# A change to a kernel

A Trainium2 kernel in raw Bass. Each change is traced through the code before it is run; then its result is given, and at the end why.

## The inputs

From the reference program:

~~~python
kernel_name = 'mk_lm_tower_d2_tok_ids1024_r4_1f61da'
~~~

The reference program's inputs, by name, type and shape:

~~~text
x: int32 [8, 256]
L0_tok_head_weight_proj: float32 [256, 256]
L0_tok_head_weight: float32 [256, 5002]
L0_tok_tail_weight_proj_0: float32 [256, 64]
L0_tok_tail_weight_0: float32 [64, 15000]
L0_tok_tail_weight_proj_1: float32 [256, 16]
L0_tok_tail_weight_1: float32 [16, 30000]
L0_attn_Wq: float32 [4, 256, 256]
L0_attn_bq: float32 [4, 256]
L0_attn_Wk: float32 [4, 256, 256]
L0_attn_bk: float32 [4, 256]
L0_attn_Wv: float32 [4, 256, 256]
L0_attn_bv: float32 [4, 256]
L0_attn_Wo: float32 [4, 256, 256]
L0_attn_bo: float32 [4, 256]
L0_attn_ln1_s: float32 [4, 256]
L0_attn_ln1_b: float32 [4, 256]
L0_attn_W1: float32 [4, 256, 1024]
L0_attn_b1: float32 [4, 1024]
L0_attn_W2: float32 [4, 1024, 256]
L0_attn_b2: float32 [4, 256]
L0_attn_ln2_s: float32 [4, 256]
L0_attn_ln2_b: float32 [4, 256]
L0_ffn_Ws1: float32 [256, 128]
L0_ffn_Ws2: float32 [128, 256]
L0_ffn_W1: float32 [8, 256, 128]
L0_ffn_W2: float32 [8, 128, 256]
L0_ffn_Wr: float32 [256, 8]
L1_attn_Wq: float32 [16, 16, 16]
L1_attn_Wp: float32 [256, 256]
L1_attn_bp: float32 [256]
L1_ffn_gate_weight: float32 [64, 256]
L1_ffn_e_bias: float32 [64]
L1_ffn_w1: float32 [64, 128, 256]
L1_ffn_w2: float32 [64, 256, 128]
L1_ffn_w3: float32 [64, 128, 256]
L1_ffn_shared_gate: float32 [256, 256]
L1_ffn_shared_up: float32 [256, 256]
L1_ffn_shared_down: float32 [256, 256]
~~~

## The kernel

This version passes the check below. Parts that the changes do not touch are left out, as marked.

~~~python
import numpy as np
import concourse.bass as bass
from concourse import mybir
from contextlib import ExitStack
F32 = mybir.dt.float32
BF16 = mybir.dt.bfloat16
I32 = mybir.dt.int32
U32 = mybir.dt.uint32
ALU = mybir.AluOpType
ACT = mybir.ActivationFunctionType
AX = mybir.AxisListType
P = 128
T = 2048
D = 256
KD = D // P
NT = T // P
CH = 512
NC = T // CH
TPC = CH // P
SEQ = 256
# ... lines 21 to 23 left out
EW = sum(EMB)
# ... lines 25 to 34 left out
    def __init__(self, eng, sem, base=0):
        self.eng, self.sem, self.base, self.n = eng, sem, base, 0
# ... lines 37 to 40 left out
def make_identity(nc, ident, made, eng):
    eng.memset(ident[:, :], 0.0).then_inc(made, 1)
    eng.wait_ge(made, 1)
    eng.affine_select(out=ident[:, :], in_=ident[:, :], compare_op=ALU.not_equal, fill=1.0,
                      base=0, pattern=[[-1, P]], channel_multiplier=1).then_inc(made, 1)
# ... lines 46 to 49 left out
        last = dve.bn_stats(stats[:, j, :], src[:, j, :])
# ... lines 51 to 53 left out
        last = dve.bn_aggr(mv[:, j, :], stats[:, j, :])
# ... lines 55 to 58 left out
        last = dve.tensor_scalar(dst[:, j, :], src[:, j, :], mv[:, j, 0:1], rstd[:, j:j + 1],
                                 ALU.subtract, ALU.mult)
    return last
def embed_phase(nc, ctx0, g, a):
    ctx = ExitStack()
    with nc.cleanup_on_exit(), ctx:
        def sb(name, shape, dt=F32):
            return ctx.enter_context(nc.sbuf_tensor(name, shape, dt))
        def pb(name, shape, dt=F32):
            return ctx.enter_context(nc.psum_tensor(name, shape, dt))
        def sem(name):
            return nc.alloc_semaphore(name)
        ids = sb("e_ids", [P, NT], I32)
        idx = sb("e_idx", [P, 3, NT], I32)
        rows = sb("e_rows", [P, NT, EW])
        proj = sb("e_proj", [P, 3, D])
        rowsT = sb("e_rowsT", [P, 2, 3, P])
        stats = sb("e_stats", [P, TPC, 6])
# ... lines 77 to 92 left out
        s_y = sem("e_projected")
        s_h = sem("e_h_ready")
# ... lines 95 to 103 left out
        ident, h, XT = g["ident"], g["h"], g["XT"]
# ... lines 105 to 211 left out
        last = dve.bn_aggr(mv[:, t, :], stats[:, t, :])
# ... lines 213 to 221 left out
ITEMS = BLOCKS * NC
RING = 4
PER_STEP = 3 * KD + KF + KD + KD
# ... lines 225 to 235 left out
def blocks_phase(nc, ctx0, g, a):
    ctx = ExitStack()
    with nc.cleanup_on_exit(), ctx:
        def sb(name, shape, dt=F32):
            return ctx.enter_context(nc.sbuf_tensor(name, shape, dt))
        def pb(name, shape, dt=F32):
            return ctx.enter_context(nc.psum_tensor(name, shape, dt))
        def sem(name):
            return nc.alloc_semaphore(name)
        ident, XT = g["ident"], g["XT"]
# ... lines 246 to 273 left out
        stats = sb("b_stats", [P, TPC, 6])
# ... lines 275 to 282 left out
        pR = [pb(f"b_pR{i}", [P, CH]) for i in range(KD)]
# ... lines 284 to 296 left out
        s_h = sem("b_h_ready")
# ... lines 298 to 342 left out
        def _(pe):
            def body(s, l):
# ... lines 345 to 347 left out
                at = NC * PER_STEP * l
# ... lines 349 to 427 left out
        def _(act):
# ... lines 429 to 431 left out
            def body(s, l):
# ... lines 433 to 435 left out
                at = NC * PER_STEP * l
# ... lines 437 to 511 left out
        def _(pool):
# ... lines 513 to 524 left out
            ROWS, SUMS = SLOTS // ITEMS, T // ITEMS
# ... lines 526 to 534 left out
        def _(dve):
# ... lines 536 to 538 left out
            def body(s, l):
# ... lines 540 to 604 left out
def shared0_phase(nc, ctx0, g, a):
    ctx = ExitStack()
    with ctx:
        def sb(name, shape, dt=F32):
            return ctx.enter_context(nc.sbuf_tensor(name, shape, dt))
        def pb(name, shape, dt=F32):
            return ctx.enter_context(nc.psum_tensor(name, shape, dt))
        def sem(name):
            return ctx.enter_context(nc.semaphore(name))
        ident, h, XT, prob = g["ident"], g["h"], g["XT"], g["prob"]
# ... lines 615 to 617 left out
        stats = sb("f_stats", [P, NT, 6])
# ... lines 619 to 633 left out
        pR = [pb(f"f_pR{i}", [P, CH]) for i in range(KD)]
        pL = pb("f_pL", [P, 512])
        pH = pb("f_pH", [P, CH])
        pD = pb("f_pD", [P, TPC, D])
        s_w = sem("f_weights_loaded")
        s_mh = sem("f_mhalf_made")
        s_n = sem("f_rows_natural")
        s_nr = sem("f_rows_added")
# ... lines 642 to 657 left out
        s_c = sem("f_count_done")
# ... lines 659 to 665 left out
        def _(pe):
# ... lines 667 to 701 left out
            pe.matmul(pL[:, 0:1], g["ones"][:, :], most[:, :], start=True, stop=True).then_inc(s_c, 1)
        @block.scalar
        def _(act):
# ... lines 705 to 710 left out
            for c in range(NC):
# ... lines 712 to 714 left out
                act.activation(relu[:, :], pH[:, :], ACT.Relu).then_inc(s_re, 1)
# ... lines 716 to 726 left out
        def _(dve):
            chain = Chain(dve, s_dve)
            for c in range(NC):
                hc = h[:, c * TPC:(c + 1) * TPC, :]
                dve.wait_ge(s_n, c + 1)
                dve.tensor_tensor(hc, hc, (pN, pD)[c % 2][:, :, :], ALU.add).then_inc(s_nr, 1)
                dve.wait_ge(s_nr, c + 1)
# ... lines 734 to 737 left out
            for c in range(NC):
# ... lines 739 to 758 left out
                dve.tensor_tensor(hc, hc, pD[:, :, :], ALU.add).then_inc(s_ha, 1)
            dve.wait_ge(s_lr, NC)
            dve.tensor_reduce(most[:, :], prob[:, :, :], AX.XY, ALU.max).then_inc(s_mo, 1)
            dve.wait_ge(s_c, 1)
# ... lines 763 to 765 left out
def routed0_phase(nc, ctx0, g, a):
    ctx = ExitStack()
    with ctx:
        def sb(name, shape, dt=F32):
            return ctx.enter_context(nc.sbuf_tensor(name, shape, dt))
        def sem(name):
            return ctx.enter_context(nc.semaphore(name))
# ... lines 773 to 778 left out
        pH = ctx.enter_context(nc.psum_tensor("r_pH", [P, CH], F32))
        pD = ctx.enter_context(nc.psum_tensor("r_pD", [P, TPC, D], F32))
        s_w = sem("r_weights_loaded")
# ... lines 782 to 789 left out
        def _(sp):
            any_routed = sp.value_load(flag[0:1, 0:1], min_val=0, max_val=P)
            with sp.If(any_routed > 0):
                with sp.Fori(0, EXPERTS0) as e:
                    sp.wait_ge(s_d, NC * e + 1)
                    sp.dma_start(w1[:, :, :], a["w1r"][bass.ds(e, 1), :, :].rearrange("e (k p) n -> p (e k) n", p=P)).then_inc(s_w, 16)
                    sp.dma_start(w2[:, :], a["w2r"][bass.ds(e, 1), :, :].rearrange("e p n -> p (e n)")).then_inc(s_w, 16)
                sp.nop()
        @block.tensor
        def _(pe):
            any_routed = pe.value_load(flag[0:1, 0:1], min_val=0, max_val=P)
            with pe.If(any_routed > 0):
                pe.sem_inc(s_d, 1)
                with pe.Fori(0, EXPERTS0) as e:
                    pe.wait_ge(s_w, 32 * e + 32)
                    for c in range(NC):
                        for k in range(KD):
                            last = pe.matmul(pH[:, :], w1[:, k, :], XT[:, k, c * CH:(c + 1) * CH], start=(k == 0), stop=(k == KD - 1))
# ... lines 808 to 815 left out
        def _(act):
            any_routed = act.value_load(flag[0:1, 0:1], min_val=0, max_val=P)
            with act.If(any_routed > 0):
                with act.Fori(0, EXPERTS0) as e:
                    for c in range(NC):
                        act.wait_ge(s_h1, NC * e + c + 1)
                        act.activation(relu[:, :], pH[:, :], ACT.Relu).then_inc(s_re, 1)
                act.nop()
        @block.vector
        def _(dve):
            any_routed = dve.value_load(flag[0:1, 0:1], min_val=0, max_val=P)
            with dve.If(any_routed > 0):
                dve.sem_inc(s_ha, 1)
                with dve.Fori(0, EXPERTS0) as e:
                    dve.tensor_copy(pe_col[:, :], prob[:, :, bass.ds(e, 1)]).then_inc(s_pr, 1)
                    dve.wait_ge(s_pr, e + 1)
                    for c in range(NC):
                        dve.wait_ge(s_re, NC * e + c + 1)
                        dve.tensor_tensor(act2[:, :], relu[:, :], relu[:, :], ALU.mult).then_inc(s_sq, 1)
                        dve.wait_ge(s_d, NC * e + c + 2)
                        for j in range(TPC):
                            t = c * TPC + j
                            last = dve.scalar_tensor_tensor(h[:, t, :], pD[:, j, :], pe_col[:, t:t + 1], h[:, t, :],
                                                            ALU.mult, ALU.add)
                        last.then_inc(s_ha, 1)
                        dve.wait_ge(s_ha, NC * e + c + 2)
                dve.nop()
HEADS = 16
# ... lines 844 to 850 stand in the diff
ERING = 2 * QUAD
def queries_phase(nc, ctx0, g, a):
    ctx = ExitStack()
    with ctx:
        def sb(name, shape, dt=F32):
            return ctx.enter_context(nc.sbuf_tensor(name, shape, dt))
        def pb(name, shape, dt=F32):
            return ctx.enter_context(nc.psum_tensor(name, shape, dt))
        def sem(name):
            return ctx.enter_context(nc.semaphore(name))
        ident, h, qn = g["ident"], g["h"], g["qn"]
        wq = sb("q_wq", [P, 2, KD, P])
        stats = sb("q_stats", [P, NT, 6])
# ... lines 864 to 867 left out
        xn = sb("q_xn", [P, 2, TPC, D])
        xT = sb("q_xT", [P, 2, KD, CH])
        part = sb("q_part", [P, 2, SPLIT, KD, CH], BF16)
        rest = sb("q_rest", [P, KD, CH])
        pR = [pb(f"q_pR{i}", [P, CH]) for i in range(KD)]
        pQ = [pb(f"q_pQ{i}", [P, CH]) for i in range(KD)]
        pN = [pb(f"q_pN{i}", [P, 2, D]) for i in range(2)]
        s_w = sem("q_weights_loaded")
        s_c = sem("q_constants_made")
# ... lines 877 to 892 left out
        def _(sp):
            sp.dma_start(wq[:, :, :, :], a["wq1"].rearrange("i k p n -> p i k n")).then_inc(s_w, 16)
            for c in range(NC):
                sp.wait_ge(s_p3, c + 1)
                for i in range(SPLIT):
                    for k in range(KD):
                        sp.dma_start(g["qparts"][c * CH // SEQ:(c + 1) * CH // SEQ, k, i, :, :].rearrange("s p t -> p s t"),
                                     part[:, c % 2, i, k, :].rearrange("p (s t) -> p s t", t=SEQ)).then_inc(s_st[c % 2], 16)
            for i in range(2):
                sp.wait_ge(s_st[i], 16 * SPLIT * KD * NC // 2)
        @block.gpsimd
        def _(pool):
            pool.memset(mhalf[:, :], -0.5).then_inc(s_c, 1)
# ... lines 906 to 918 stand in the diff
            def xn_transposed(c):
                pe.wait_ge(s_xn, c + 1)
                if c:
                    pe.wait_ge(s_x, c)
                to_columns(pe, pR, xn[:, c % 2, :, :], ident).then_inc(s_r, 1)
            xn_transposed(0)
            for c in range(NC):
                pe.wait_ge(s_x, c + 1)
                if c:
                    pe.wait_ge(s_r1, c)
                for k in range(KD):
                    last = pe.matmul(pQ[k][:, :], wq[:, 0, k, :], xT[:, c % 2, k, :], start=True, stop=True)
                last.then_inc(s_q, 1)
# ... lines 932 to 941 left out
        def _(act):
            def x_copied(c):
# ... lines 944 to 946 left out
                for k in range(KD):
                    last = act.activation(xT[:, c % 2, k, :], pR[k][:, :], ACT.Copy)
                last.then_inc(s_x, 1)
            x_copied(0)
            for c in range(NC):
                act.wait_ge(s_q, c + 1)
                if c >= 2:
                    act.wait_ge(s_st[c % 2], 16 * SPLIT * KD * (c // 2))
# ... lines 955 to 958 left out
                act.activation(part[:, c % 2, 1, :, :], rest[:, :, :], ACT.Copy).then_inc(s_p2, 1)
# ... lines 960 to 962 left out
        def _(dve):
            chain = Chain(dve, s_dve)
            dve.tensor_copy(g["ident_b"][:, :], ident[:, :]).then_inc(s_dve, 1)
            chain.n += 1
            for t in range(NT):
                last = dve.bn_stats(stats[:, t, :], h[:, t, :])
            rows_scaled = normaliser(dve, chain, last, h, stats, mv, veps, 1e-5, s_ve, s_rs, rstd)
            rows_scaled(0, xn[:, 0, :, :]).then_inc(s_xn, 1)
            for c in range(NC):
# ... lines 972 to 978 left out
                for k in range(KD):
                    last = dve.tensor_tensor(rest[:, k, :], pQ[k][:, :], part[:, c % 2, 0, k, :], ALU.subtract)
                last.then_inc(s_r1, 1)
                dve.wait_ge(s_n, c + 1)
                for i in range(2):
                    last = dve.tensor_copy(qn[:, c * TPC + 2 * i:c * TPC + 2 * i + 2, :, :],
                                           pN[i][:, :, :].rearrange("p a (h d) -> p a h d", d=DH))
                last.then_inc(s_ne, 1)
                dve.wait_ge(s_p2, c + 1)
                dve.wait_ge(s_r1, c + 1)
                dve.tensor_tensor(part[:, c % 2, 2, :, :], rest[:, :, :], part[:, c % 2, 1, :, :], ALU.subtract).then_inc(s_p3, 1)
            dve.wait_ge(s_ne, NC)
def attention_phase(nc, ctx0, g, a):
    ctx = ExitStack()
    with ctx:
        def sb(name, shape, dt=F32):
            return ctx.enter_context(nc.sbuf_tensor(name, shape, dt))
        def pb(name, shape, dt=F32):
# ... lines 997 to 1015 stand in the diff
        y = sb("a_y", [P, NTS, D])
        yT = sb("a_yT", [P, KD, SEQ])
# ... lines 1018 to 1026 stand in the diff
        s_pk = [sem(f"a_packs{i}_loaded") for i in range(PACKS)]
        s_qs = sem("a_qs_ready")
        s_s = sem("a_scores_done")
        s_m = sem("a_max_ready")
        s_nr = sem("a_max_parts_ready")
        s_sp = sem("a_max_rest_ready")
        s_nt = sem("a_max_transposed")
        s_nte = sem("a_maxT_ready")
        s_b = sem("a_shifted_done")
        s_e = sem("a_exp_ready")
        s_o = sem("a_heads_done")
        s_ot = sem("a_quad_copied")
        s_r = sem("a_quad_transposed")
        s_rr = sem("a_sums_inverted")
        s_y = sem("a_y_ready")
        s_yt = sem("a_y_transposed")
# ... lines 1043 to 1078 stand in the diff
                for j in range(NTS):
                    last = pool.tensor_copy(qs[:, n % PACKS, j, :, 0:DH], qn[:, NTS * n + j, :, :])
# ... lines 1081 to 1119 stand in the diff
                    for part in range(QUAD):
                        hd = k * QUAD + part
# ... lines 1122 to 1222 stand in the diff
                dve.tensor_tensor(nrest[:, :, :], nmax[:, :, :], npart[:, :, 0:HEADS], ALU.subtract).then_inc(s_sp, 1)
                dve.wait_ge(s_sp, n + 1)
                dve.tensor_copy(npart[:, :, HEADS:2 * HEADS], nrest[:, :, :]).then_inc(s_nr, 1)
# ... lines 1226 to 1279 stand in the diff
CAP = 256
NG = 8
TG = 4
EPG = NEXP // NG
ROUTE_SCALE = 2.5
SLOTS = NEXP * CAP
XW = D + 1 + NEXP
SPE = CAP // P
KSTEP = 2
KSTEPS = TOPK // KSTEP
KS = 2
HID = 128
def router_phase(nc, ctx0, g, a):
    ctx = ExitStack()
    with ctx:
        def sb(name, shape, dt=F32):
            return ctx.enter_context(nc.sbuf_tensor(name, shape, dt))
        def pb(name, shape, dt=F32):
            return ctx.enter_context(nc.psum_tensor(name, shape, dt))
        def sem(name):
            return ctx.enter_context(nc.semaphore(name))
        ident, h, ones_b, before, xT = (g[n] for n in ("ident", "h", "ones_b", "before", "XT"))
# ... lines 1302 to 1304 left out
        sdown = sb("m_sdown", [P, KS, D])
# ... lines 1306 to 1337 left out
        slot = sb("m_slot", [P, TPC, NEXP])
# ... lines 1339 to 1349 left out
        pR = [pb(f"m_pR{i}", [P, CH]) for i in range(KD)]
# ... lines 1351 to 1353 left out
        pA = [pb(f"m_pA{i}", [P, CH]) for i in range(2 * KS)]
        s_w = sem("m_weights_loaded")
        s_c = sem("m_constants_made")
# ... lines 1357 to 1366 left out
        s_m = sem("m_mask_ready")
        s_p = sem("m_ranks_done")
# ... lines 1369 to 1378 left out
        s_h = sem("m_h_added")
        block = ctx.enter_context(nc.Block())
        @block.sync
        def _(sp):
            sp.dma_start(gate[:, :, :], a["gate"].rearrange("(k p) n -> p k n", p=P)).then_inc(s_w, 16)
            sp.dma_start(ebias[:, :], a["ebias"].rearrange("(o n) -> o n", o=1).to_broadcast([P, NEXP])).then_inc(s_w, 16)
            sp.dma_start(sgate[:, :, :], a["sgate"].rearrange("(k p) n -> p k n", p=P)).then_inc(s_w, 16)
            sp.dma_start(sup[:, :, :], a["sup"].rearrange("(k p) n -> p k n", p=P)).then_inc(s_w, 16)
            sp.dma_start(sdown[:, :, :], a["sdown"].rearrange("(k p) n -> p k n", p=P)).then_inc(s_w, 16)
            for l in range(NC):
                sp.wait_ge(s_h, l + 1)
# ... lines 1390 to 1393 left out
        def _(pool):
            pool.memset(mhalf[:, :], -0.5).then_inc(s_c, 1)
            pool.memset(ones_b[:, :], 1.0).then_inc(s_c, 1)
            pool.memset(before[:, :], 1.0).then_inc(s_c, 1)
            pool.memset(lower[:, :, :], 1.0).then_inc(s_c, 1)
            pool.wait_ge(s_c, 4)
            pool.affine_select(out=before[:, :], in_=before[:, :], compare_op=ALU.is_gt, fill=0.0, base=0,
                               pattern=[[1, P]], channel_multiplier=-1).then_inc(s_c, 1)
            pool.affine_select(out=lower[:, :, :], in_=lower[:, :, :], compare_op=ALU.is_gt, fill=0.0, base=0,
                               pattern=[[1, NG], [-1, NG]], channel_multiplier=0).then_inc(s_c, 1)
            pool.iota(first_i[:, :], [[CAP, NEXP]], base=1, channel_multiplier=0).then_inc(s_c, 1)
            pool.iota(tok_i[:, :], [[P, NT]], base=0, channel_multiplier=1).then_inc(s_c, 1)
# ... lines 1406 to 1503 left out
        def _(dve):
# ... lines 1505 to 1581 left out
            def shared_added(l):
                dve.wait_ge(s_d, l + 1)
                for i in range(2):
                    rows = h[:, l * TPC + 2 * i:l * TPC + 2 * i + 2, :]
# ... lines 1586 to 1615 left out
RINGX = 4
# ... lines 1617 to 1628 left out
def experts_phase(nc, ctx0, g, a):
    ctx = ExitStack()
    with ctx:
        def sb(name, shape, dt=F32):
            return ctx.enter_context(nc.sbuf_tensor(name, shape, dt))
        def pb(name, shape, dt=F32):
            return ctx.enter_context(nc.psum_tensor(name, shape, dt))
        def sem(name):
            return ctx.enter_context(nc.semaphore(name))
        ident, taken, ones_b, before = g["ident"], g["taken"], g["ones_b"], g["before"]
# ... lines 1639 to 1648 left out
        sel = sb("x_sel", [P, P])
        count = sb("x_count", [1, 1])
# ... lines 1651 to 1653 left out
        both = sb("x_both", [1, 1])
# ... lines 1655 to 1657 left out
        rows = sb("x_rows", [P, RINGX, SPE, XW])
# ... lines 1659 to 1670 left out
        s_c = sem("x_chosen_counted")
# ... lines 1672 to 1680 left out
        s_o = sem("x_sums_joined")
# ... lines 1682 to 1688 left out
        s_y = sem("x_down_done")
# ... lines 1690 to 1695 left out
        def _(sp):
            chosen = load_chosen(sp)
            def load(i, u, used=None):
                e = sp.value_load(erow[0:1, 0, u], min_val=0, max_val=NEXP - 1)
                at = sp.value_load(erow[0:1, 1, u], min_val=0, max_val=NEXP)
# ... lines 1701 to 1727 left out
        def _(pool):
            pool.iota(unit_i[:, :], [[1, P]], base=0, channel_multiplier=0).then_inc(s_i, 1)
            pool.iota(expert_i[:, :], [[0, P]], base=0, channel_multiplier=1).then_inc(s_i, 1)
# ... lines 1731 to 1739 left out
            def body(s, l):
                if 2 <= s:
                    e = s - 2
                    pool.wait_ge(s_ye, RINGX * l + e + 3)
                    pool.wait_ge(s_ad[e % 2], 32 * (RINGX // 2 * l + e // 2) + 64)
                    pool.sem_inc(s_turn, 1)
                    for i in range(SPE):
                        pool.indirect_dma_start(
                            sums[e % 2][:, :], bass.IndirectOffsetOnAxis(ap=home[:, e % RINGX, i:i + 1].bitcast(U32), axis=0),
                            ye[:, e % RINGX, i, :], None, bounds_check=T + CAP - 1, oob_is_err=True,
                            compute_op=ALU.add).then_inc(s_ad[e % 2], 16)
            expert_steps(pool, chosen, body)
            pool.wait_ge(s_end, 1)
            JOIN = 4
            for i in range(JOIN):
                part = slice(i * T // JOIN, (i + 1) * T // JOIN)
                pool.dma_start(g["out"][part, :], g["odd"][part, :], accum_op=ALU.add, max_dma_last_dim=8192).then_inc(s_o, 16)
            pool.wait_ge(s_o, 16 * JOIN)
        @block.tensor
        def _(pe):
            pe.matmul(pX[0][:, 0:P], taken[:, :], ones_b[:, :], start=True, stop=True).then_inc(s_c, 1)
# ... lines 1761 to 1768 left out
            def body(s, l):
                i0 = RINGX * l
                pe.wait_ge(s_rw[s % RINGX], 16 * (l + s // RINGX + 1))
                for i in range(SPE):
                    for k in range(KD):
                        last = pe.transpose(pX[s % 2][:, k * CAP + i * P:k * CAP + (i + 1) * P],
                                            rows[:, s % RINGX, i, k * P:(k + 1) * P], ident[:, :])
                last.then_inc(s_t, 1)
                if 1 <= s:
                    e = s - 1
                    pe.wait_ge(s_wt[e % RINGX], 16 * (l + e // RINGX + 1))
                    pe.wait_ge(s_xt, i0 + e + 1)
                    for u in range(2):
                        for k in range(KD):
                            o = (u * KD + k) * HID
                            last = pe.matmul(pU[e % 2][:, u, :], wt[:, e % RINGX, o:o + HID],
                                             rowsT[:, e % RINGX, k * CAP:(k + 1) * CAP], start=(k == 0), stop=(k == KD - 1))
                    last.then_inc(s_u, 1)
                if 2 <= s:
                    e = s - 2
                    pe.wait_ge(s_hd, i0 + e + 1)
                    pe.wait_ge(s_ye, i0 + e + 1)
                    for i in range(SPE):
                        last = pe.matmul(pY[e % 2][:, i, :], hid[:, e % RINGX, i * P:(i + 1) * P],
                                         wt[:, e % RINGX, 2 * KD * HID:], start=True, stop=True)
                    last.then_inc(s_y, 1)
            expert_steps(pe, chosen, body)
        @block.scalar
        def _(act):
            def body(s, l):
                i0 = RINGX * l
                act.wait_ge(s_t, i0 + s + 1)
                act.activation(rowsT[:, s % RINGX, :], pX[s % 2][:, :], ACT.Copy).then_inc(s_xt, 1)
                if 1 <= s:
                    e = s - 1
                    act.wait_ge(s_u, i0 + e + 1)
                    act.activation(sg[:, e % RINGX, :], pU[e % 2][:, 0, :], ACT.Sigmoid).then_inc(s_sg, 1)
                if 2 <= s:
                    e = s - 2
                    act.wait_ge(s_y, i0 + e + 1)
                    act.wait_ge(s_ad[e % 2], 32 * (RINGX // 2 * l + e // 2) + 32)
                    for i in range(SPE):
                        last = act.activation(ye[:, e % RINGX, i, :], pY[e % 2][:, i, :], ACT.Copy, scale=share[:, e % RINGX, i:i + 1])
                    last.then_inc(s_ye, 1)
# ... lines 1813 to 1817 left out
        def _(dve):
# ... lines 1819 to 1823 left out
            dve.wait_ge(s_c, 1)
# ... lines 1825 to 1827 left out
            dve.tensor_copy(count[:, :], pX[1][0:1, P:P + 1])
            link(dve.tensor_copy(place[:, :], pX[1][:, 0:1]))
            dve.scalar_tensor_tensor(sel[:, :], unit[:, :], place[:, :], chosen[:, :], ALU.is_equal, ALU.mult).then_inc(s_se, 1)
            link(dve.tensor_scalar(below[:, :, :].rearrange("o g h -> o (g h)"), unit[0:1, 0:NEXP:RINGX // 2], count[:, :], None,
                                   ALU.is_lt))
            link(dve.tensor_reduce(groups[:, :], below[:, :, :].rearrange("o g h -> o h g"), AX.X, ALU.add))
            dve.tensor_copy(counts[:, 0:1], count[:, :])
            dve.tensor_scalar(counts[:, 1:3], groups[:, :], 1.0, 16.0, ALU.add, ALU.mult)
            link(dve.tensor_tensor(both[:, :], groups[:, 0:1], groups[:, 1:2], ALU.add))
            dve.tensor_scalar(counts[:, 3:4], groups[:, 0:1], 16.0, None, ALU.mult)
            dve.tensor_scalar(counts[:, 4:5], both[:, :], 32.0, 64.0, ALU.mult, ALU.add)
            dve.wait_ge(s_lt, 1)
            dve.tensor_copy(erow[:, 0, :], pU[0][0:1, 1, 0:P])
            link(dve.tensor_scalar(erow[:, 1, :], pU[0][0:1, 1, P:2 * P], float(NEXP), None, ALU.add))
            dve.sem_inc(s_tb, 1)
            n_chosen = load_chosen(dve)
            def addressed(s, l):
                e = dve.value_load(erow[0:1, 0, bass.ds(RINGX * l + s, 1)], min_val=0, max_val=NEXP - 1)
                dve.wait_ge(s_rw[s % RINGX], 16 * (l + s // RINGX + 1))
                dve.wait_ge(s_ad[s % 2], 32 * (RINGX // 2 * l + s // 2) + 32)
                dve.tensor_copy(home[:, s % RINGX, :], rows[:, s % RINGX, :, D])
                dve.tensor_copy(share[:, s % RINGX, :], rows[:, s % RINGX, :, bass.ds(e + D + 1, 1)].rearrange("p i o -> p (i o)")).then_inc(s_hm, 1)
            def body(s, l):
                addressed(s, l)
                if 1 <= s:
                    e = s - 1
                    n = RINGX * l + e + 1
                    dve.wait_ge(s_sg, n)
                    dve.tensor_tensor(sgg[:, e % RINGX, :], sg[:, e % RINGX, :], pU[e % 2][:, 0, :], ALU.mult).then_inc(s_g1, 1)
                    dve.wait_ge(s_g1, n)
                    dve.tensor_tensor(hid[:, e % RINGX, :], sgg[:, e % RINGX, :], pU[e % 2][:, 1, :], ALU.mult).then_inc(s_hd, 1)
            expert_steps(dve, n_chosen, body)
# ... lines 1860 to 1866 stand in the diff
    g["taken"] = ctx.enter_context(nc.sbuf_tensor("taken", [P, P], BF16))
    g["ones_b"] = ctx.enter_context(nc.sbuf_tensor("ones_b", [P, P], BF16))
    g["before"] = ctx.enter_context(nc.sbuf_tensor("before", [P, P], BF16))
def build(nc, a, out):
    ctx = ExitStack()
    with ctx:
        g = {}
        g["ident"] = ctx.enter_context(nc.sbuf_tensor("ident", [P, P], F32))
        g["ones"] = ctx.enter_context(nc.sbuf_tensor("ones", [P, P], F32))
        g["h"] = ctx.enter_context(nc.sbuf_tensor("h", [P, NT, D], F32))
        g["XT"] = ctx.enter_context(nc.sbuf_tensor("XT", [P, KD, T], F32))
        g["prob"] = ctx.enter_context(nc.sbuf_tensor("prob", [P, NT, EXPERTS0], F32))
        g["routed"] = ctx.enter_context(nc.sbuf_tensor("routed", [P, 1], I32))
        g["qparts"] = nc.dram_tensor("qparts", (SEQS, KD, SPLIT, P, SEQ), BF16, kind="Internal").ap()
        g["xe"] = nc.dram_tensor("xe", (SLOTS + CAP, XW), F32, kind="Internal").ap()
        g["odd"] = nc.dram_tensor("odd", (T + CAP, D), F32, kind="Internal").ap()
        g["out"] = out
        g["carrier"] = ctx.enter_context(nc.sbuf_tensor("carrier", [P, 1], F32))
        g["junk"] = ctx.enter_context(nc.sbuf_tensor("junk", [P, 4, SEQ], F32))
# ... lines 1886 to 1894 left out
def kernel(**inputs):
# ... lines 1896 to 1906 left out
    for hd in range(P // DH):
        rows = slice(hd * DH, (hd + 1) * DH)
# ... lines 1909 to 1936 left out
~~~

## The check

Each version is built for the chip and then run in the instruction-level simulator with its race detector on. The run must end, and the outputs must be finite and agree with the reference within bounds. A version can fail by a data race, a semaphore race, a deadlock, NaN or inf, wrong values, a read of memory that it has not written, or a refusal by the build. The simulator fills memory that was never written with NaN and refuses most reads of bytes that still belong to an earlier tile.

## Change 1, to the kernel above

~~~diff
--- before.py
+++ after.py
@@ -844,7 +844,8 @@
 DH = 16
 SEQS = T // SEQ
 SPLIT = 3
-PAIRS = ((0, 3), (1, 3), (2, 2))
+PAIRS = ((0, 3), (1, 2), (2, 1))
+ROWS = DH * sum(n for _, n in PAIRS)
 QUAD = 4
 HW = P // QUAD
 PACKS = 3
@@ -906,13 +907,6 @@
             pool.wait_ge(s_c, 1)
             pool.wait_ge(s_ve, 1)
             pool.tensor_tensor(rstd[:, :], veps[:, :], mhalf[:, :], ALU.pow).then_inc(s_rs, 1)
-            sel = g["sel"]
-            pool.memset(sel[:, :, :], 0.0).then_inc(s_c, 1)
-            for i in range(SPLIT):
-                pool.wait_ge(s_c, 2 + i)
-                pool.affine_select(out=sel[:, :, :], in_=sel[:, :, :], compare_op=ALU.not_equal, fill=1.0,
-                                   base=-HEADS * i, pattern=[[-1, HEADS], [0, P]], channel_multiplier=1).then_inc(s_c, 1)
-            pool.wait_ge(s_c, 2 + SPLIT)
         @block.tensor
         def _(pe):
             pe.wait_ge(s_w, 16)
@@ -997,19 +991,19 @@
             return ctx.enter_context(nc.psum_tensor(name, shape, dt))
         def sem(name):
             return ctx.enter_context(nc.semaphore(name))
-        ident, h, qn, sel = g["ident"], g["h"], g["qn"], g["sel"]
+        ident, h, qn = g["ident"], g["h"], g["qn"]
         NTS = SEQ // P
+        AHEAD, ONES = 8, 4
         QUADS = HEADS // QUAD
         wp = sb("a_wp", [P, KD, D])
-        bp = sb("a_bp", [1, D])
-        one = sb("a_one", [1, P])
+        bp = sb("a_bp", [P, D])
         left = sb("a_left", [P, PACKS, HEADS, SEQ], BF16)
         right = sb("a_right", [P, PACKS, HEADS, SEQ], BF16)
         qs = sb("a_qs", [P, PACKS, NTS, HEADS, HW])
         nmax = sb("a_nmax", [P, NTS, HEADS])
         nrest = sb("a_nrest", [P, NTS, HEADS])
         npart = sb("a_npart", [P, NTS, P], BF16)
-        nT = sb("a_nT", [P, PACKS, SEQ], BF16)
+        nT = sb("a_nT", [SPLIT * HEADS, PACKS, SEQ], BF16)
         ET = sb("a_ET", [P, ERING, NTS, SEQ])
         OT = sb("a_OT", [P, 2, SEQ])
         rrec = sb("a_rrec", [P, QUADS, NTS, QUAD])
@@ -1018,9 +1012,10 @@
         pA = [pb(f"a_pA{i}", [P, NTS, SEQ]) for i in range(2)]
         pB = [pb(f"a_pB{i}", [P, NTS, SEQ]) for i in range(2)]
         pO = [pb(f"a_pO{i}", [P, SEQ]) for i in range(2)]
-        pR = pb("a_pR", [P, NTS, P])
+        pRM = pb("a_pRM", [P, 2, NTS, P])
+        pR = pRM[:, 0, :, :]
         pC = pb("a_pC", [P, KD, SEQ])
-        pM = pC[:, 0, :].bitcast(BF16)[:, 0:SEQ]
+        pM = pRM[:, 1, :, :].rearrange("p t q -> p (t q)").bitcast(BF16)[:, 0:SEQ]
         pH = pC[:, :, :].rearrange("p k t -> p (k t)").rearrange("p (n d) -> p n d", d=D)
         s_w = sem("a_weights_loaded")
         s_one = sem("a_constants_made")
@@ -1043,36 +1038,59 @@
         s_yte = sem("a_yT_ready")
         s_p = sem("a_projected")
         s_h = sem("a_h_added")
+        s_bp = sem("a_bias_loaded")
+        s_hb = sem("a_bias_added")
+        s_sf = [sem(f"a_shift{i}_landed") for i in range(PACKS)]
         block = ctx.enter_context(nc.Block())
-        def sequences(eng, body):
-            body(0, 0)
-            with eng.Fori(0, (SEQS - 2) // PACKS) as l:
-                for i in range(1, PACKS + 1):
-                    body(i, l)
-            body(SEQS - 1, 0)
+        def maxima_by(step):
+            if step < 0:
+                return HEADS
+            return min(SEQS * HEADS, HEADS + min(step + 1 + AHEAD, (3 * (step + 1) + 1) // 2))
+        def maxima_at(step):
+            return range(maxima_by(step - 1), maxima_by(step))
+        def turned_at(n):
+            return next(u for u in range(SEQS * HEADS) if maxima_by(u) >= HEADS * (n + 1)) + 2
+        turns = {turned_at(n): n for n in range(1, SEQS)}
         @block.sync
         def _(sp):
             sp.dma_start(wp[:, :, :], a["wp"].rearrange("(k p) n -> p k n", p=P)).then_inc(s_w, 16)
-            sp.dma_start(bp[:, :], a["bp"].rearrange("(o n) -> o n", o=1)).then_inc(s_w, 16)
-            for n in range(SEQS):
+            sp.dma_start(bp[:, :], a["bp"].rearrange("(o n) -> o n", o=1).to_broadcast([P, D])).then_inc(s_bp, 16)
+            def operands(n):
                 if n >= PACKS:
                     sp.wait_ge(s_b, HEADS * (n - PACKS + 1))
+                at = 0
                 for part, count in PAIRS:
-                    at = slice(part * SPLIT * DH, (part * SPLIT + count) * DH)
+                    here = slice(at, at + count * DH)
+                    at += count * DH
                     for k in range(KD):
                         hd = slice(k * (HEADS // KD), (k + 1) * (HEADS // KD))
-                        sp.dma_start(right[at, n % PACKS, hd, :].rearrange("r h t -> r (h t)"),
+                        sp.dma_start(right[here, n % PACKS, hd, :].rearrange("r h t -> r (h t)"),
                                      g["qparts"][n, k, 0:count].rearrange("s (r h) t -> r s (h t)", r=DH))\
                             .then_inc(s_pk[n % PACKS], 16)
-                        sp.dma_start(left[at, n % PACKS, hd, :].rearrange("r h t -> r (h t)"),
+                        sp.dma_start(left[here, n % PACKS, hd, :].rearrange("r h t -> r (h t)"),
                                      g["qparts"][n, k, part].rearrange("(r h) t -> r (h t)", r=DH).unsqueeze(1)
                                      .to_broadcast([DH, count, HEADS // KD * SEQ])).then_inc(s_pk[n % PACKS], 16)
+            def shift(n):
+                sp.wait_ge(s_nte, n + 1)
+                if n >= PACKS:
+                    sp.wait_ge(s_b, HEADS * (n - PACKS + 1))
+                sp.dma_start(right[ROWS:ROWS + SPLIT, n % PACKS, :, :], nT[:, n % PACKS, :]).then_inc(s_sf[n % PACKS], 16)
+            for n in range(PACKS):
+                operands(n)
+            sp.wait_ge(s_one, ONES)
+            for n in range(SEQS):
+                shift(n)
+                if 1 <= n and n + PACKS - 1 < SEQS:
+                    operands(n + PACKS - 1)
         @block.gpsimd
         def _(pool):
-            pool.memset(one[:, :], 1.0).then_inc(s_one, 1)
             pool.memset(npart[:, :, :], 0.0).then_inc(s_one, 1)
             pool.memset(qs[:, :, :, :, DH:DH + 1], 1.0).then_inc(s_one, 1)
             pool.memset(qs[:, :, :, :, DH + 1:], 0.0).then_inc(s_one, 1)
+            pool.wait_ge(s_bp, 16)
+            for n in range(SEQS):
+                rows = h[:, NTS * n:NTS * (n + 1), :]
+                pool.tensor_tensor(rows, rows, bp[:, :].unsqueeze(1).to_broadcast([P, NTS, D]), ALU.add).then_inc(s_hb, 1)
             for n in range(SEQS):
                 if n >= PACKS:
                     pool.wait_ge(s_o, QUADS * (n - PACKS + 1))
@@ -1081,39 +1099,39 @@
                 last.then_inc(s_qs, 1)
         @block.tensor
         def _(pe):
-            pe.wait_ge(s_one, 4)
-            pe.wait_ge(s_w, 32)
-            def maxima(i, l, hd):
-                slot, n = i % PACKS, HEADS * (PACKS * l + i) + hd
+            pe.wait_ge(s_one, ONES)
+            pe.wait_ge(s_w, 16)
+            def maxima(m):
+                n, hd = divmod(m, HEADS)
+                slot = n % PACKS
                 if hd == 0:
-                    pe.wait_ge(s_pk[slot], 16 * 2 * KD * len(PAIRS) * (l + i // PACKS + 1))
-                if i or hd >= 2:
-                    pe.wait_ge(s_m, n - 1)
+                    pe.wait_ge(s_pk[slot], 16 * 2 * KD * len(PAIRS) * (n // PACKS + 1))
+                if m >= 2:
+                    pe.wait_ge(s_m, m - 1)
                 for nt in range(NTS):
-                    last = pe.matmul(pA[hd % 2][:, nt, :], left[:, slot, hd, nt * P:(nt + 1) * P], right[:, slot, hd, :],
+                    last = pe.matmul(pA[hd % 2][:, nt, :], left[0:ROWS, slot, hd, nt * P:(nt + 1) * P], right[0:ROWS, slot, hd, :],
                                      start=True, stop=True)
                 last.then_inc(s_s, 1)
-            def maxima_transposed(i, l):
-                pe.wait_ge(s_nr, 3 * (PACKS * l + i) + 3)
-                if i >= 2:
-                    pe.wait_ge(s_h, PACKS * l + i - 1)
+            def maxima_transposed(n):
+                pe.wait_ge(s_nr, 3 * n + 3)
+                if n:
+                    pe.wait_ge(s_nte, n)
                 for nt in range(NTS):
                     last = pe.transpose(pM[:, nt * P:(nt + 1) * P], npart[:, nt, :], g["ident_b"][:, :])
                 last.then_inc(s_nt, 1)
-            def shifted(i, l, hd):
-                slot, n = i % PACKS, HEADS * (PACKS * l + i) + hd
+            def shifted(n, hd):
+                slot = n % PACKS
                 if hd == 0:
-                    pe.wait_ge(s_nte, PACKS * l + i + 1)
-                pe.wait_ge(s_e, n + 1)
+                    pe.wait_ge(s_sf[slot], 16 * (n // PACKS + 1))
+                pe.wait_ge(s_e, HEADS * n + hd + 1)
                 for mt in range(NTS):
-                    pe.matmul(pB[hd % 2][:, mt, :], left[:, slot, hd, mt * P:(mt + 1) * P], right[:, slot, hd, :],
-                              start=True, stop=False)
-                    last = pe.matmul(pB[hd % 2][:, mt, :], sel[:, hd, :], nT[:, slot, :], start=False, stop=True)
+                    last = pe.matmul(pB[hd % 2][:, mt, :], left[0:ROWS + SPLIT, slot, hd, mt * P:(mt + 1) * P], right[0:ROWS + SPLIT, slot, hd, :],
+                                     start=True, stop=True)
                 last.then_inc(s_b, 1)
-            def values(i, l, k):
-                n, slot = QUADS * (PACKS * l + i) + k, i % PACKS
+            def values(i, k):
+                n, slot = QUADS * i + k, i % PACKS
                 if k == 0:
-                    pe.wait_ge(s_qs, PACKS * l + i + 1)
+                    pe.wait_ge(s_qs, i + 1)
                 pe.wait_ge(s_ot, n + 1)
                 pe.wait_ge(s_e, QUAD * (n + 1) + 2)
                 for mt in range(NTS):
@@ -1122,101 +1140,100 @@
                         last = pe.matmul(pO[k % 2][part * HW:(part + 1) * HW, :], qs[:, slot, mt, hd, :],
                                          ET[:, hd % ERING, mt, :], start=(mt == 0), stop=(mt == NTS - 1))
                 last.then_inc(s_o, 1)
-            def quad_transposed(i, l, k):
-                n = QUADS * (PACKS * l + i) + k
+            def quad_transposed(i, k):
+                n = QUADS * i + k
                 pe.wait_ge(s_ot, n + 3)
                 pe.wait_ge(s_y, n + 1)
                 for nt in range(NTS):
                     last = pe.transpose(pR[:, nt, :], OT[:, k % 2, nt * P:(nt + 1) * P], ident[:, :])
                 last.then_inc(s_r, 1)
-            def y_transposed(i, l):
-                pe.wait_ge(s_y, QUADS * (PACKS * l + i + 1) + 1)
-                pe.wait_ge(s_nte, min(i + 2, SEQS) if isinstance(l, int) else PACKS * l + i + 2)
+            def y_transposed(i):
+                pe.wait_ge(s_y, QUADS * (i + 1) + 1)
+                if i:
+                    pe.wait_ge(s_h, i)
                 for nt in range(NTS):
                     for k in range(KD):
                         last = pe.transpose(pC[:, k, nt * P:(nt + 1) * P], y[:, nt, k * P:(k + 1) * P], ident[:, :])
                 last.then_inc(s_yt, 1)
-            def project(i, l):
-                pe.wait_ge(s_yte, PACKS * l + i + 1)
+            def project(i):
+                pe.wait_ge(s_yte, i + 1)
                 for nt in range(NTS):
                     for k in range(KD):
-                        pe.matmul(pH[:, nt, :], yT[:, k, nt * P:(nt + 1) * P], wp[:, k, :], start=(k == 0), stop=False)
-                    last = pe.matmul(pH[:, nt, :], one[:, :], bp[:, :], start=False, stop=True)
+                        last = pe.matmul(pH[:, nt, :], yT[:, k, nt * P:(nt + 1) * P], wp[:, k, :], start=(k == 0), stop=(k == KD - 1))
                 last.then_inc(s_p, 1)
-            def body(i, l):
+            for m in range(HEADS):
+                maxima(m)
+            maxima_transposed(0)
+            for i in range(SEQS):
                 for hd in range(HEADS):
-                    if i < SEQS - 1 and hd < HEADS - 1:
-                        if hd == 0:
-                            maxima(i + 1, l, 0)
-                        maxima(i + 1, l, hd + 1)
-                    shifted(i, l, hd)
+                    u = HEADS * i + hd
+                    if u in turns:
+                        maxima_transposed(turns[u])
+                    for m in maxima_at(u):
+                        maxima(m)
+                    shifted(i, hd)
                     if hd in (7, 11, 15):
-                        values(i, l, hd // QUAD - 1)
+                        values(i, hd // QUAD - 1)
                     if i and hd == 3:
-                        values(i - 1, l, QUADS - 1)
+                        values(i - 1, QUADS - 1)
                     if hd in (9, 13):
-                        quad_transposed(i, l, hd // QUAD - 2)
+                        quad_transposed(i, hd // QUAD - 2)
                     if i and hd in (1, 5):
-                        quad_transposed(i - 1, l, hd // QUAD + 2)
+                        quad_transposed(i - 1, hd // QUAD + 2)
                     if i and hd == 8:
-                        y_transposed(i - 1, l)
+                        y_transposed(i - 1)
                     if i and hd == 10:
-                        project(i - 1, l)
-                if i < SEQS - 1:
-                    maxima_transposed(i + 1, l)
-            for hd in range(HEADS):
-                maxima(0, 0, hd)
-            maxima_transposed(0, 0)
-            sequences(pe, body)
-            values(SEQS - 1, 0, QUADS - 1)
-            quad_transposed(SEQS - 1, 0, QUADS - 2)
-            quad_transposed(SEQS - 1, 0, QUADS - 1)
-            y_transposed(SEQS - 1, 0)
-            project(SEQS - 1, 0)
+                        project(i - 1)
+            values(SEQS - 1, QUADS - 1)
+            quad_transposed(SEQS - 1, QUADS - 2)
+            quad_transposed(SEQS - 1, QUADS - 1)
+            y_transposed(SEQS - 1)
+            project(SEQS - 1)
         @block.scalar
         def _(act):
             for i in range(2):
                 act.sem_inc(s_e, 1)
                 act.sem_inc(s_ot, 1)
-            def maxima_copied(i, l):
-                act.wait_ge(s_nt, PACKS * l + i + 1)
-                act.activation(nT[:, i % PACKS, :], pM, ACT.Copy).then_inc(s_nte, 1)
-            def quad_copied(i, l, k):
-                n = QUADS * (PACKS * l + i) + k
+            def maxima_copied(n):
+                act.wait_ge(s_nt, n + 1)
+                act.activation(nT[:, n % PACKS, :], pM[0:SPLIT * HEADS, :], ACT.Copy).then_inc(s_nte, 1)
+            def quad_copied(i, k):
+                n = QUADS * i + k
                 act.wait_ge(s_o, n + 1)
                 act.wait_ge(s_r, n + 1)
                 act.activation(OT[:, k % 2, :], pO[k % 2][:, :], ACT.Copy).then_inc(s_ot, 1)
-            def y_copied(i, l):
-                act.wait_ge(s_yt, PACKS * l + i + 1)
+            def y_copied(i):
+                act.wait_ge(s_yt, i + 1)
                 act.activation(yT[:, :, :], pC[:, :, :], ACT.Copy).then_inc(s_yte, 1)
-            def body(i, l):
+            maxima_copied(0)
+            for i in range(SEQS):
                 for hd in range(HEADS):
-                    n = HEADS * (PACKS * l + i) + hd
+                    n = HEADS * i + hd
+                    if n - 1 in turns:
+                        maxima_copied(turns[n - 1])
                     act.wait_ge(s_b, n + 1)
                     if hd % QUAD == 0 and (i or hd >= ERING):
-                        act.wait_ge(s_o, QUADS * (PACKS * l + i) + hd // QUAD - 1)
+                        act.wait_ge(s_o, QUADS * i + hd // QUAD - 1)
                     act.activation(ET[:, hd % ERING, :, :], pB[hd % 2][:, :, :], ACT.Exp, scale=4.0).then_inc(s_e, 1)
                     if hd in (7, 11, 15):
-                        quad_copied(i, l, hd // QUAD - 1)
+                        quad_copied(i, hd // QUAD - 1)
                     if i and hd == 3:
-                        quad_copied(i - 1, l, QUADS - 1)
+                        quad_copied(i - 1, QUADS - 1)
                     if i and hd == 9:
-                        y_copied(i - 1, l)
-                if i < SEQS - 1:
-                    maxima_copied(i + 1, l)
-            maxima_copied(0, 0)
-            sequences(act, body)
-            quad_copied(SEQS - 1, 0, QUADS - 1)
-            y_copied(SEQS - 1, 0)
+                        y_copied(i - 1)
+            quad_copied(SEQS - 1, QUADS - 1)
+            y_copied(SEQS - 1)
         @block.vector
         def _(dve):
-            def maximum(i, l, hd):
-                dve.wait_ge(s_s, HEADS * (PACKS * l + i) + hd + 1)
+            def maximum(m):
+                hd = m % HEADS
+                dve.wait_ge(s_s, m + 1)
                 dve.tensor_reduce(nmax[:, :, hd], pA[hd % 2][:, :, :], AX.X, ALU.max, negate=True).then_inc(s_m, 1)
-            def split(i, l):
-                n = PACKS * l + i
+                if hd == HEADS - 1:
+                    split(m // HEADS)
+            def split(n):
                 dve.wait_ge(s_m, HEADS * (n + 1))
-                if i:
+                if n:
                     dve.wait_ge(s_nt, n)
                 dve.tensor_copy(npart[:, :, 0:HEADS], nmax[:, :, :]).then_inc(s_nr, 1)
                 dve.wait_ge(s_nr, 3 * n + 1)
@@ -1226,54 +1243,45 @@
                 dve.wait_ge(s_nr, 3 * n + 2)
                 dve.tensor_tensor(npart[:, :, 2 * HEADS:SPLIT * HEADS], nrest[:, :, :], npart[:, :, HEADS:2 * HEADS], ALU.subtract)\
                     .then_inc(s_nr, 1)
-            def divide(i, l, k):
-                n = QUADS * (PACKS * l + i) + k
-                quad = pR[:, :, :].rearrange("p t (g c) -> p t g c", c=HW)
+            def divide(i, k):
+                n = QUADS * i + k
+                quad = pR.rearrange("p t (g c) -> p t g c", c=HW)
                 dve.wait_ge(s_r, n + 3)
                 dve.reciprocal(rrec[:, k, :, :], quad[:, :, :, DH]).then_inc(s_rr, 1)
                 dve.wait_ge(s_rr, n + 1)
                 if k == 0 and i:
-                    dve.wait_ge(s_yt, PACKS * l + i)
+                    dve.wait_ge(s_yt, i)
                 dve.tensor_tensor(y[:, :, k * QUAD * DH:(k + 1) * QUAD * DH].rearrange("p t (g d) -> p t g d", d=DH),
                                   quad[:, :, :, 0:DH], rrec[:, k, :, :].unsqueeze(3).to_broadcast([P, NTS, QUAD, DH]), ALU.mult)\
                     .then_inc(s_y, 1)
-            def add(i, l):
-                n = PACKS * l + i
-                dve.wait_ge(s_p, n + 1)
-                rows = h[:, NTS * i:NTS * (i + 1), :] if isinstance(l, int) else h[:, bass.ds(NTS * n, NTS), :]
+            def add(i):
+                dve.wait_ge(s_p, i + 1)
+                dve.wait_ge(s_hb, i + 1)
+                rows = h[:, NTS * i:NTS * (i + 1), :]
                 dve.tensor_tensor(rows, rows, pH[:, :, :], ALU.add).then_inc(s_h, 1)
-                dve.wait_ge(s_h, n + 1)
-                for j in range(NTS):
-                    t = NTS * n + j
-                    if isinstance(l, int):
-                        dve.bn_stats(g["stats"][:, t, :], h[:, t, :])
-                    else:
-                        dve.bn_stats(g["stats"][:, bass.ds(t, 1), :], h[:, bass.ds(t, 1), :])
-            def body(i, l):
-                for hd in range(HEADS):
-                    if i < SEQS - 1 and hd < HEADS - 1:
-                        if hd == 0:
-                            maximum(i + 1, l, 0)
-                        maximum(i + 1, l, hd + 1)
-                        if hd == HEADS - 2:
-                            split(i + 1, l)
-                    if hd in (10, 14):
-                        divide(i, l, hd // QUAD - 2)
-                    if i and hd in (2, 6):
-                        divide(i - 1, l, hd // QUAD + 2)
-                    if i and hd == 11:
-                        add(i - 1, l)
-            dve.wait_ge(s_one, 4)
+                dve.wait_ge(s_h, i + 1)
+                for t in range(NTS * i, NTS * (i + 1)):
+                    dve.bn_stats(g["stats"][:, t, :], h[:, t, :])
+            dve.memset(left[ROWS:ROWS + SPLIT, :, :, :], 1.0).then_inc(s_one, 1)
+            dve.wait_ge(s_one, ONES)
             dve.sem_inc(s_y, 1)
             for i in range(2):
                 dve.sem_inc(s_r, 1)
-            for hd in range(HEADS):
-                maximum(0, 0, hd)
-            split(0, 0)
-            sequences(dve, body)
-            divide(SEQS - 1, 0, QUADS - 2)
-            divide(SEQS - 1, 0, QUADS - 1)
-            add(SEQS - 1, 0)
+            for m in range(HEADS):
+                maximum(m)
+            for i in range(SEQS):
+                for hd in range(HEADS):
+                    for m in maxima_at(HEADS * i + hd):
+                        maximum(m)
+                    if hd in (10, 14):
+                        divide(i, hd // QUAD - 2)
+                    if i and hd in (2, 6):
+                        divide(i - 1, hd // QUAD + 2)
+                    if i and hd == 11:
+                        add(i - 1)
+            divide(SEQS - 1, QUADS - 2)
+            divide(SEQS - 1, QUADS - 1)
+            add(SEQS - 1)
             dve.wait_ge(s_h, SEQS)
 NEXP = 64
 TOPK = 8
@@ -1860,7 +1868,6 @@
 def second_layer_tensors(nc, ctx, g):
     g["ident_b"] = ctx.enter_context(nc.sbuf_tensor("ident_b", [P, P], BF16))
     g["qn"] = ctx.enter_context(nc.sbuf_tensor("qn", [P, NT, HEADS, DH], F32))
-    g["sel"] = ctx.enter_context(nc.sbuf_tensor("sel", [P, HEADS, P], BF16))
     g["stats"] = ctx.enter_context(nc.sbuf_tensor("stats", [P, NT, 6], F32))
     g["ksteps"] = ctx.enter_context(nc.sbuf_tensor("ksteps", [1, NT], I32))
     g["kwait"] = ctx.enter_context(nc.sbuf_tensor("kwait", [1, 1], I32))
~~~

### Trace

1. The hunks, in order.
- Constants: `PAIRS` counts become 3, 2, 1, and `ROWS` = 16·6 = 96.
- queries Pool: the `sel` block and its `s_c` waits go.
- Tensors: `bp` becomes [P, D] and `one` goes. `nT` has 48 partitions. `pRM` [P, 2, NTS, P] fp32 holds both `pR` and `pM`, so `pM` leaves `pC`.
- New semaphores `s_bp`, `s_hb`, `s_sf[0..2]`, and the schedule helpers `maxima_by` and `turns`.
- SP: packed operand rows, plus a `shift` DMA from `nT` to `right[96:99]`.
- Pool: the bias is added to `h`, incrementing `s_hb`.
- PE: unrolled, the shift is folded into a K=99 matmul, and the waits in `maxima_transposed` and `y_transposed` change.
- ACT: `maxima_copied` runs at step turn+1.
- DVE: memset of `left[96:99]`, `split` called inside `maximum`, `add` waits on `s_hb`.
- `g["sel"]` is removed.

2. PSUM layout. With NTS = 2, `pRM` is 2·2·128·4 = 2048 bytes per partition, exactly one bank. `pR` covers bytes 0–1023. `pM` covers bytes 1024–1535 (256 bf16). Both span 128 partitions on the PE side. The Trainium skill, "PSUM — Partial Sum Buffer", states that two engines on one bank and quadrant collide even at disjoint columns, reads against reads included. The accesses to this bank are:
- PE `quad_transposed` writes `pR`.
- DVE `divide` reads `pR`.
- PE `maxima_transposed` writes `pM`.
- ACT `maxima_copied` reads `pM[0:48]`, quadrants 0 and 1.

Every cross-engine pair needs an order. Before the change `pM` shared a bank with `pC`, guarded by `s_h` and `s_nte`.

3. The turn steps. `maxima_by(u)` = 16 + min(u+9, (3u+4)//2).
- n=1 needs the min ≥ 16. u=9 gives 31//2 = 15, and u=10 gives min(19, 17) = 17. So the turn is at 12.
- n=2 needs 32, so u+9 = 32, u = 23 (73//2 = 36 suffices), and the turn is at 25, which is i=1, hd=9.
- n=3 gives u=39 and turn 41. Further turns are 57, 73, 89, and for n=7 the need is 112, u=103, turn 105.

For n ≥ 2 the transpose comes at the start of PE step hd=9, and the ACT copy at the start of ACT step hd=10. For n=1 these are hd=12 and hd=13.

4. Turn n=2, PE transpose against DVE reads of `pR`. The last divide before it is `divide(0,3)` at DVE step u=22. `maxima_transposed(2)` waits on `s_nr` ≥ 9, raised by `split(2)`. That call sits in `maximum(47)`; `maxima_by(22)` = 47 and `maxima_by(23)` = 48, so it is DVE step 23, after `divide(0,3)` in the DVE queue. The earlier divide is therefore ahead of the increment on the same engine. The next divide, `divide(1,0)` at step 26, waits on `s_r` ≥ 7. That count comes from `quad_transposed(1,0)`, issued after the `pM` transposes, and matmuls complete in program order. This pair closes.

5. Turn n=2, ACT read of `pM` against the PE write of `pR`. PE step 25 runs `maxima_transposed(2)`, `maxima(49)`, `shifted(1,9)`, then `quad_transposed(1,0)`. The ACT copy sits before exp of n=26 and after exp of n=25. Does anything make the PE wait for that copy?
- `shifted(1,9)` waits on `s_e` ≥ 26. With 2 initial counts, that means exp 23 is done.
- `quad_transposed(1,0)` has n=4 and waits on `s_ot` ≥ 7, five copies, the fifth being `quad_copied(1,0)` at ACT hd=7.
- It also waits on `s_y` ≥ 5, which is `divide(0,3)`.

No `s_nte` wait stands there. ACT finishes exp 25 after `shifted(1,9)`, then reads `pM`, just as the PE writes `pR` in the same bank on quadrants 0–1. In the other direction ACT waits on `s_nt` ≥ 3, `s_b` ≥ 26 and, in `y_copied(0)`, `s_yt` ≥ 1, and all are raised before the `pR` write. The two accesses have no order in either direction.

6. The same copy against `divide(1,0)`. DVE waits on `s_r` ≥ 7 and on `s_s` for `maximum(50)`, issued in PE step 26 before `shifted(1,10)`. `maxima(50)` waits only on `s_m`. No chain reaches the ACT copy, so the ACT read and the DVE read of one bank are unordered too. The pattern of steps 5 and 6 repeats at turns 41 to 105.

7. Turn n=1, the earliest. PE step 12 begins with the `pM` transposes, after `s_nr` ≥ 6. `split(1)` follows `maximum(31)`; `maxima_by(9)` = 31 and `maxima_by(10)` = 33, so it runs in DVE step 10, before `divide(0,0)` of that step. `divide(0,0)` waits on `s_r` ≥ 3, given in PE step 9.
- Does the PE wait for that divide before step 12? Step 11 runs `maxima(33)` only (`maxima_by(11)` = 16+18 = 34), waiting on `s_m` ≥ 32, which is `maximum(31)`, ahead of the divide.
- `values(0,1)` waits only on ACT.

So the PE write of `pM` and the DVE read of `pR` in `divide(0,0)` are unordered on the same bank, and the split they both follow releases them almost together. This is the first unordered pair.

8. Operands and the shift.
- The rows fill 0–47, 48–79 and 80–95. The DMA count per slot stays at 12, matching `16 * 2 * KD * len(PAIRS)`.
- The shift source is 48×256 elements, partition index part·16+head. The destination is 3×16×256, so the order matches.
- `left[96:99]` is memset on DVE from partition 96, a quadrant start. `s_one` receives 3 Pool increments plus 1 DVE increment, which gives ONES = 4.
- The dropped pairs are lower-order bf16 products, around 2^-24 relative.

9. SP order. `shift(1)` is followed by `operands(3)`, which waits on `s_b` ≥ 16. `maxima(48)` at u=24 needs it, after `shifted(0,15)`. `shift(2)` needs the copy at ACT step 26, and `shifted(2,0)` is at step 32. No cycle forms: each wait points to an earlier step.

10. Reuse of `nT`. `maxima_copied(3)` overwrites slot 0, read by `shift(0)`. The PE waited on `s_sf[0]` ≥ 16 in `shifted(0,0)` before raising `s_nt` to 4, which the copy waits on.

11. The bias on `h`. Pool adds before DVE, through `dve.wait_ge(s_hb, i + 1)`, with one incrementing engine. `pC` reuse is held by `pe.wait_ge(s_h, i)`, which follows `project(i-1)` and hence `y_copied(i-1)`. Removing `sel` leaves `s_c` with its single increment and the wait for 1.

12. Weighing. Counts, deadlock and values hold in the printed lines. The fault is `pR` and `pM` sharing one bank with no semaphore between their users. It appears first as `maxima_transposed(1)` against `divide(0,0)`, then at each turn as the ACT copy against `quad_transposed` and `divide`. The missing order holds on every schedule. The bytes are disjoint, so detection rests on the bank rule. The forecast is a PSUM bank conflict reported as a data race.

Verdict before the run: it fails with a data race (chance of passing: 22 in 100).

### Result

The version failed with a data race.

~~~text
PsumBankConflict: PSUM bank conflict (core 0): PE WRITE(a_pRM) and the earlier DVE READ(a_pRM) both use PSUM bank 6, partitions 0-31, and nothing orders them: the earlier instruction is DVE instruction #1069 and engine PE is only synchronized with DVE instructions through #1067.
Prior Instruction I-6411 : DVE Reciprocal wait:S[a_quad_transposed]>=3 out=[dt.float32@a_rrec_set:[[32, 128], [1, 8]]] in=[dt.float32@a_pRM_set+16:[[512, 128], [32, 8]]]  update:S[a_sums_inverted]++1
Current Instruction I-4714 :  PE Matmult wait:S[a_maxT_ready]>=1 out=[dt.bfloat16@a_pRM_set+512:[[1024, 128], [1, 128]]] in=[dt.bfloat16@ident_b_set:[[128, 128], [1, 128]], dt.bfloat16@a_npart_set:[[256, 128], [1, 128]]] start_tensor_calc=True stop_tensor_calc=True is_transpose=True tile_size=(128, 128) tile_position=(0, 0) 
~~~

## Trying a fix

Step 7 found the reported pair: `maxima_transposed(1)` writes `pM` while the reciprocal of `divide(0,0)`, waiting on `a_quad_transposed` >= 3, reads `pR`, both in bank 6 of `a_pRM`. Steps 5 and 6 name the later pairs, which need the ACT copy ordered before `quad_transposed`.

~~~diff
--- before.py
+++ after.py
@@ -1117,4 +1117,5 @@
                 if n:
                     pe.wait_ge(s_nte, n)
+                    pe.wait_ge(s_y, max(1, QUADS * (n - 1)) + 1)
                 for nt in range(NTS):
                     last = pe.transpose(pM[:, nt * P:(nt + 1) * P], npart[:, nt, :], g["ident_b"][:, :])
@@ -1144,4 +1145,5 @@
                 n = QUADS * i + k
                 pe.wait_ge(s_ot, n + 3)
+                pe.wait_ge(s_nte, 1 + sum(t <= QUAD * n + 9 for t in turns))
                 pe.wait_ge(s_y, n + 1)
                 for nt in range(NTS):
~~~

Quad q is transposed at step 9 + 4q. Before turn 12 one quad stands, and before turn n >= 2 there are 4(n - 1), so `s_y` covers every earlier divide. The `s_nte` wait puts each ACT copy before the next `pR` write, and `s_r` passes that order to the divides. The risk is a deadlock, but the awaited divide is at DVE step 10 or earlier than its turn, and each copy needs only `shifted` of its turn step. Chance of passing: 86 in 100.

The patched version passed the check.

The run confirms that bank 6 has no unordered pair left; the patched version was not run on a chip. The patch cures the fault and keeps the change. For n ≥ 2 the `s_y` wait repeats the order of step 4. The patch gives up the overlap of `pM` work with divides and `pR` writes. "each copy needs only `shifted` of its turn step" leaves out `act.wait_ge(s_nt, n + 1)`; the PE issues those transposes before that `shifted`, so this wait adds no deadlock. No run tested either wait alone.

## Why change 1 failed

The deciding rule is in the Trainium skill, "PSUM — Partial Sum Buffer": two engines on one bank and quadrant collide even at disjoint columns.

Before the change `pM` lay in `pC`, so the divide's reads of `pR` were in another tensor. The users of `pC` were ordered by the `s_h` wait in `maxima_transposed` and the `s_nte` wait in `y_transposed`.

By the same page, an overlap on a chip raises `PSUM_COLLISION` and colliding readers mostly get wrong data (not run).

The trace in hindsight. The forecast was right. Step 7 decided it, on the bank layout of step 2.

The result settles the doubt in step 12: between two engines in PSUM the checker goes by bank and partitions, not by bytes. The message names only the pair of step 7; the pairs of steps 5 and 6 rest on the code, and the patched version orders them with the `s_nte` wait in `quad_transposed`.

To carry over. When two PSUM views are packed into one 2 KiB bank, list every engine that touches either view and find, with real step numbers, a semaphore chain for each cross-engine pair that shares a 32-partition quadrant, disjoint bytes included. Check the first turn of a computed schedule separately, since it can fall at a different step from the rest.
